# A change to a kernel

A Trainium2 kernel in raw Bass. Each change is traced through the code before it is run; then its result is given, and at the end why.

## The inputs

From the reference program:

~~~python
kernel_name = 'mk_macaron_d1_jaxref_r4_6ec191'
_drawn_inputs = setup_inputs
def setup_inputs(seed: int=0):
    np.random.seed(seed)
    _w = jnp.asarray
    def _L0_attn_setup():
        import jax, jax.numpy as jnp
        import numpy as np
        import math
        D_MODEL = 256
        NUM_HEADS = 16
        HEAD_DIM = D_MODEL // NUM_HEADS
        key = jax.random.key(seed)
        k_x, k_qkv, k_o = jax.random.split(key, 3)
        B, S = (2, 512)
        x = jax.random.normal(k_x, (B, S, D_MODEL), dtype=jnp.float32)
        sigma_qkv = math.sqrt(2.0 / (D_MODEL + 3 * D_MODEL))
        w_qkv = jax.random.truncated_normal(k_qkv, -3.0, 3.0, (3 * D_MODEL, D_MODEL), dtype=jnp.float32) * sigma_qkv
        sigma_o = math.sqrt(2.0 / (D_MODEL + D_MODEL))
        w_out = jax.random.truncated_normal(k_o, -3.0, 3.0, (D_MODEL, D_MODEL), dtype=jnp.float32) * sigma_o
        return {'x': x, 'w_qkv': w_qkv, 'w_out': w_out}
    _L0_attn_in = _L0_attn_setup()
    def _L0_ffn_setup():
        import jax, jax.numpy as jnp
        import numpy as np
        K = 2
        key = jax.random.key(seed)
        ks = jax.random.split(key, 9)
        B, S, D, O, E = (4, 256, 256, 256, 8)
        sc = 0.02
        return {'x': jax.random.normal(ks[0], (B, S, D), dtype=jnp.float32), 'gate_w': jax.random.normal(ks[1], (D, E), dtype=jnp.float32) * sc, 'gate_b': jax.random.normal(ks[2], (E,), dtype=jnp.float32) * sc, 'w1': jax.random.normal(ks[3], (E, D, O), dtype=jnp.float32) * sc, 'b1': jax.random.normal(ks[4], (E, O), dtype=jnp.float32) * sc, 'w2': jax.random.normal(ks[5], (E, O, O), dtype=jnp.float32) * sc, 'b2': jax.random.normal(ks[6], (E, O), dtype=jnp.float32) * sc, 'w3': jax.random.normal(ks[7], (E, O, O), dtype=jnp.float32) * sc, 'b3': jax.random.normal(ks[8], (E, O), dtype=jnp.float32) * sc}
    _L0_ffn_in = _L0_ffn_setup()
    _d = {'L0_attn_x': _L0_attn_in['x'], 'L0_attn_w_qkv': _L0_attn_in['w_qkv'], 'L0_attn_w_out': _L0_attn_in['w_out'], 'L0_ffn_gate_w': _L0_ffn_in['gate_w'], 'L0_ffn_gate_b': _L0_ffn_in['gate_b'], 'L0_ffn_w1': _L0_ffn_in['w1'], 'L0_ffn_b1': _L0_ffn_in['b1'], 'L0_ffn_w2': _L0_ffn_in['w2'], 'L0_ffn_b2': _L0_ffn_in['b2'], 'L0_ffn_w3': _L0_ffn_in['w3'], 'L0_ffn_b3': _L0_ffn_in['b3']}
    _x0 = _d['L0_attn_x']
    _d['L0_attn_x'] = jax.random.normal(jax.random.fold_in(jax.random.key(seed), 1), (1, 4096, 256), dtype=_x0.dtype)
    del _x0
    return _d
def setup_inputs(seed=0):
    import zlib
    import numpy as np
    out = dict(_drawn_inputs(seed))
    spreads = {}
    factors = {'L0_ffn_gate_w': 8.0,
     'L0_ffn_gate_b': 8.0,
     'L0_ffn_w1': 8.0,
     'L0_ffn_b1': 8.0,
     'L0_ffn_w2': 8.0,
     'L0_ffn_b2': 8.0,
     'L0_ffn_w3': 8.0,
     'L0_ffn_b3': 8.0}
    for name, (base, spread) in spreads.items():
        noise = np.random.default_rng([zlib.crc32(name.encode()), seed]).standard_normal(out[name].shape)
        drawn = base * np.exp(spread * noise) if base else spread * noise
        out[name] = jnp.asarray(drawn.astype(out[name].dtype))
    for name, factor in factors.items():
        out[name] = (out[name] * factor).astype(out[name].dtype)
    return out
~~~

## The kernel

This version passes the check below. Parts that the changes do not touch are left out, as marked.

~~~python
from contextlib import ExitStack
import concourse.bass as bass
from concourse import mybir
F32 = mybir.dt.float32
BF16 = mybir.dt.bfloat16
U32 = mybir.dt.uint32
I32 = mybir.dt.int32
ALU = mybir.AluOpType
ACT = mybir.ActivationFunctionType
AX_X = mybir.AxisListType.X
REDUCE = bass.bass_isa.ReduceOp
P = 128
S = 4096
D = 256
NT = S // P
KD = D // P
H = 16
HD = D // H
E = 8
# ... lines 20 to 23 left out
TILE = 256
TS = TILE // P
CODE_0 = (127 + 7) * P
MAGIC = 1.5 * 2 ** 30
N_TILES = (TOP * S + E * (TILE - 1)) // TILE
N_SUB = N_TILES * TS
ROW = D + E
WROW = KD * D + KD
NXG = 3
W_RING = LAYERS + 1
# ... lines 34 to 41 stand in the diff
NJ = S // QB
TPJ = QB // P
K_PARTS = (3, 2, 1)
QK_ROWS = sum(K_PARTS) * HD
M_PARTS = 2
VW = HD + 1
S_BANKS = (0, 1, 2)
A_BANKS = (3, 4, 6, 7)
H_BANKS = (3, 6, 7)
ACC_BANK = 5
WORK = 10368
P_RING = 14
SPLIT_BF, SPLIT_F = 5, 3
LEAD = 44 * QB
MAX_RING = 4
PV_LAG, PV_PAUSE, FINISH_LAG, DIVIDE_LAG = 5, 2, 3, 2
GRID = 32
MAX_ROW_LAG = 4
LOAD_PIECES = [(part, c, half) for part in range(len(K_PARTS)) for c in range(2) for half in range(2)]
LOAD_FIRST, LOAD_EVERY = 24, 5
# ... lines 62 to 72 left out
ROUTE = ["logits", "col_max", "shifted", "col_sum", "inv_sum", "probs"]
# ... lines 74 to 160 left out
        self.eng, self.had = eng, {}
    def wait_ge(self, sem, value):
        if value > self.had.get(sem.name, 0):
            self.eng.wait_ge(sem, value)
            self.had[sem.name] = value
class Signals:
    def __init__(self, nc, ctx):
        def one(name):
            return ctx.enter_context(nc.semaphore(name))
# ... lines 170 to 177 stand in the diff
        self.stored = one("stored")
# ... lines 179 to 185 stand in the diff
        self.chosen_tr, self.chosen_copy = many("chosen_tr", 2), many("chosen_copied", 2)
        self.slot = [many(f"slot_loaded{f}_", NXG) for f in range(2)]
        self.staged, self.xt, self.xt_copy = many("staged", 2), many("tile_tr", 2), many("tile_copied", 2)
        self.w_col, self.w_tr, self.w_row = many("weight_col", 2), many("weight_tr", 2), many("weight_row", 2)
        self.layer = [many(f"layer_mm{f}_", LAYERS) for f in range(2)]
        self.relu_a, self.relu_v = many("relu_by_scalar", 2), many("relu_by_vector", 2)
        self.weighted, self.v_part = many("weighted", 2), many("v_partial", 2)
        self.v_tr, self.v_rows, self.v_mm, self.v_half = (many("v_tr", 2), many("v_rows", 2), many("v_mm", 2),
                                                          many("v_half", 2))
        self.combined, self.x_added = many("combined", 2), many("x_added", 2)
        self.proj, self.part1, self.rest1 = one("proj_mm"), one("part1"), one("rest1")
        self.part2, self.part3 = one("part2"), one("part3")
        self.parts_stored = many("parts_stored", SPLIT_BF)
        self.v_proj, self.v_copy, self.ones = one("v_proj_mm"), one("v_copied"), one("ones_set")
        self.stack, self.stack_ones = many("stack_loaded", 2), one("stack_ones")
        self.first_stack = many("first_stack_block", NJ)
        self.a_full, self.a_done = one("a_full"), one("a_done")
        self.s_full, self.s_done = one("s_full"), one("s_done")
        self.neg_max, self.max_parts = one("neg_max"), one("max_parts")
        self.max_row = many("max_row", MAX_RING)
        self.causal, self.divided = one("causal_zeros"), one("divided")
        self.recip = one("recip")
        self.pv, self.acc = one("pv"), one("acc_copied")
        self.heads_tr, self.heads_copy = one("heads_tr"), one("heads_copied")
        self.out_mm, self.attended = one("out_mm"), one("x_attended")
def macaron_block(nc, x_in, w_qkv_t, w_out_t, gate_w, gate_b, w1, w2, w3, bias_cols, out):
    with ExitStack() as ctx:
        sig = Signals(nc, ctx)
        def sb(name, shape, dt=F32):
            return ctx.enter_context(nc.sbuf_tensor(name, shape, dt))
        x_res = sb("x_res", [P, NT, D])
        rows = sb("rows", [P, NT, ROW])
        feat = sb("feat", [P, KD, S])
        phase = sb("phase", [P, E * LAYERS * WROW])
        work = sb("work", [P, WORK])
        ident = sb("ident", [P, P])
        ident_bf = sb("ident_bf", [P, P], BF16)
        stats = sb("stats", [P, NT, 6])
        mean_var = sb("mean_var", [P, NT, 2])
# ... lines 225 to 231 stand in the diff
        parts_dram = nc.dram_tensor("qk_parts", (2, 3, D, S), BF16).ap()
        mask_bf = sb("mask_bf", [P, P], BF16)
        before = sb("before", [P, P], BF16)
        ones_bf = sb("ones_bf", [P, P], BF16)
        zeros_bf = sb("zeros_bf", [P, QB], BF16)
        carry = sb("carry", [P, E, NT])
        lo_ids = sb("lo_ids", [P, P], BF16)
        hi_ids = sb("hi_ids", [P, N_SUB], BF16)
# ... lines 240 to 250 left out
        def fcarve(n):
            fat[0] += n
            return feat[:, 1, fat[0] - n:fat[0]]
        logits = fcarve(NT * E).rearrange("p (i e) -> p i e", e=E)
# ... lines 255 to 262 left out
        small = sb("small", [P, 12, NT])
        per_expert = sb("per_expert", [P, 12, E])
        code = sb("code", [P, N_SUB])
        row_no_f = sb("row_no_f", [P, N_SUB])
        row_no = sb("row_no", [P, N_SUB], U32)
        tile_exp = sb("tile_exp", [P, N_TILES])
        tile_exp_i = sb("tile_exp_i", [P, N_TILES], I32)
        tile_hot = sb("tile_hot", [P, 2, E])
        tile_hots = sb("tile_hots", [P, V_ROWS])
        v_part = sb("v_part", [P, KD, N_TILES])
# ... lines 273 to 278 stand in the diff
            assert wat[0] <= WORK
            return work[:, wat[0] - n:wat[0]]
        experts = phase[:, :].rearrange("p (e l w) -> p e l w", e=E, l=LAYERS)
        x_slot = carve(NXG * TS * ROW).rearrange("p (b u r) -> p b u r", b=NXG, u=TS)
        staged = carve(2 * LAYERS * WROW).rearrange("p (b l w) -> p b l w", b=2, l=LAYERS)
        acts = carve(3 * 2 * KD * TILE).rearrange("p (l b k s) -> p l b k s", l=3, b=2, k=KD)
        weighted = carve(2 * KD * TILE).rearrange("p (b m s) -> p b m s", b=2, m=KD)
# ... lines 286 to 290 left out
        chosen_t = feat[0:V_ROWS, 0, S // 2:S].bitcast(BF16)
# ... lines 292 to 309 left out
        p_ring = feat[:, :, :].rearrange("p k s -> p (k s)")[:, 0:P_RING * QB].rearrange("p (r s) -> p r s", r=P_RING)
# ... lines 311 to 323 left out
        s_places, s_steps, S_ALL = bank_places()
        last_score = last_scores()
        pv_at = pv_places()
        def s_bank(what, n):
            return bank[S_BANKS[s_places[what, n][0] % len(S_BANKS)]]
        def value_of(what, n):
            return s_places[what, n][1]
# ... lines 331 to 337 stand in the diff
            need = Waits(eng)
            def const(ins):
                ins.then_inc(sig.const, 1)
                n_const[0] += 1
            def after():
                need.wait_ge(sig.const, n_const[0])
            def triangle(t, value, op, fill):
                after()
                const(eng.memset(t, value))
                after()
# ... lines 348 to 353 stand in the diff
            after()
            const(eng.memset(ones_bf[:, :], 1.0))
            after()
            const(eng.memset(zeros_bf[:, :], 0.0))
            zeros_at[0] = n_const[0]
            after()
            const(eng.memset(carry[:, :, :], 1.0))
            after()
            const(eng.memset(carry[:, :, 0:1], 0.0))
            def iota(t, pattern, mult=0, base=0):
                whole = work[:, 0:t.shape[1]].bitcast(I32)
                after()
                const(eng.iota(whole, pattern=pattern, base=base, channel_multiplier=mult))
                after()
                const(eng.tensor_copy(t[:, :], whole))
# ... lines 369 to 371 left out
            const(eng.iota(token_code_bits[:, :], pattern=[[P, NT]], base=CODE_0, channel_multiplier=1))
            after()
            const(eng.tensor_copy(work[:, 0:NT], token_code_bits[:, :]))
            after()
            const(eng.tensor_scalar(work[:, NT:2 * NT], work[:, 0:NT], 2.0 ** 16, None, ALU.mult))
            after()
            const(eng.tensor_copy(token_code_bits[:, :], work[:, NT:2 * NT]))
            after()
            const(eng.tensor_copy(code_bf[:, :], token_code))
# ... lines 381 to 386 left out
            const(eng.memset(ones_e[:, :], 1.0))
            after()
            const(eng.memset(tile_hots[:, :], 0.0))
            def pe_col(n):
                return per_expert[:, n, :]
            def route(f):
# ... lines 393 to 398 left out
                need.wait_ge(sig.routed[f], ROUTED["col_max"])
                eng.partition_all_reduce(pe_col(1), pe_col(0), P, REDUCE.max).then_inc(sig.reduced[f], 1)
                need.wait_ge(sig.routed[f], ROUTED["col_sum"])
                eng.partition_all_reduce(pe_col(3), pe_col(2), P, REDUCE.add).then_inc(sig.reduced[f], 1)
            def load_tile(f, j):
                if j >= N_TILES:
                    return
                need.wait_ge(sig.routed[f], ROUTED["row_no"])
                need.wait_ge(sig.zero, 32)
                need.wait_ge(sig.table[f], 16 * GROUPS)
                need.wait_ge(sig.xt[f], 4 * (j - NXG + 1))
                need.wait_ge(sig.w_col[f], 3 * (j - NXG + 1))
                for u in range(TS):
                    n = j * TS + u
                    eng.indirect_dma_start(
                        out=x_slot[:, j % NXG, u, :], out_offset=None, in_=table[f],
# ... lines 415 to 437 left out
            def attention():
# ... lines 439 to 447 left out
                for what, n in attention_steps():
# ... lines 449 to 460 left out
                    elif what == "probs":
                        h, j, t = B_ITEMS[n]
                        lo = (t - TPJ * j) * P
                        if lo >= 0:
                            need.wait_ge(sig.s_done, value_of("probs", n))
# ... lines 466 to 480 left out
        def _(eng):
            need = Waits(eng)
            x_rows = x_in.rearrange("(i p) d -> p i d", p=P)
# ... lines 484 to 492 left out
            def store_table(f):
                need.wait_ge(sig.routed[f], ROUTED["weights"])
                for g in range(GROUPS):
                    eng.dma_start(table[f][1:S + 1, :].rearrange("(i p) r -> p i r", p=P)[:, g * GRP:(g + 1) * GRP, :],
                                  rows[:, g * GRP:(g + 1) * GRP, :]).then_inc(sig.table[f], 16)
# ... lines 498 to 505 left out
            def load_first_stack(sc):
# ... lines 507 to 510 left out
                need.wait_ge(sig.weighted[0], KD * N_TILES)
                need.wait_ge(sig.v_part[0], KD * N_TILES)
                block = slice(sc * QB, (sc + 1) * QB)
                r = 0
                for part, count in enumerate(K_PARTS):
                    q_rows = parts_dram[0, part, 0:HD, block].unsqueeze(0).to_broadcast([count, HD, QB])
                    k_rows = parts_dram[1, 0:count, 0:HD, block]
                    for c, src in enumerate((q_rows, k_rows)):
# ... lines 519 to 528 stand in the diff
                if n % 2 == 0 and n >= 4:
                    load_first_stack(n // 2 - 2)
            load_first_stack(NJ - 2)
            load_first_stack(NJ - 1)
            for what, n in attention_steps():
                if what == "end_chunk":
                    store_parts(n)
                elif what == "max_row":
                    h, j = UNITS[n]
                    b = n % MAX_RING
                    need.wait_ge(sig.s_done, value_of("max_row", n))
# ... lines 540 to 547 left out
            load_experts(1)
            store_table(1)
            for g in range(GROUPS):
                need.wait_ge(sig.x_added[1], (g + 1) * GRP // 2)
                eng.dma_start(out_rows[:, g * GRP:(g + 1) * GRP, :],
                              x_res[:, g * GRP:(g + 1) * GRP, :]).then_inc(sig.stored, 16)
            need.wait_ge(sig.stored, 16 * GROUPS)
            eng.nop()
# ... lines 556 to 569 stand in the diff
                eng.activation(rstd[:, 1, a:b], rstd[:, 0, a:b], ACT.Sqrt).then_inc(sig.sqrt[n], 1)
            def copy_feat(n, g):
                a, b = g * LN_GRP[n], (g + 1) * LN_GRP[n]
                if n == 1:
                    need.wait_ge(sig.combined[0], 2 * b - NT)
                if n == 2:
                    need.wait_ge(sig.out_mm, b * KD)
                for i0 in range(a, b, 4):
                    for k in range(KD):
                        m = i0 // 4 * KD + k
# ... lines 580 to 585 stand in the diff
                groups = NT // LN_GRP[n]
# ... lines 587 to 596 stand in the diff
                need.wait_ge(sig.routed[f], ROUTED["shifted"])
                eng.activation(probs[:, :, :], logits[:, :, :], ACT.Exp).then_inc(sig.gexp[f], 1)
                need.wait_ge(sig.routed[f], ROUTED["chosen"])
                if f == 1:
                    need.wait_ge(sig.s_full, S_ALL)
# ... lines 602 to 608 stand in the diff
                                   ACT.Copy).then_inc(sig.chosen_copy[f], 1)
            def tiles(f):
                need.wait_ge(sig.inverse[f], TOP * NT)
                if f == 1:
                    need.wait_ge(sig.pv, PV_ALL)
                for n in range(N_TILES + LAYERS):
                    j = n - 3
                    if 0 <= j < N_TILES:
# ... lines 617 to 621 left out
                    if j < N_TILES:
                        need.wait_ge(sig.xt[f], 4 * (j + 1))
                        need.wait_ge(sig.layer[f][0], j - 1)
                        eng.activation(acts[:, 0, j % 2].rearrange("p k s -> p (k s)"), bank[0][:, :],
                                       ACT.Copy).then_inc(sig.xt_copy[f], 1)
                        need.wait_ge(sig.w_tr[f], TS * (j + 1))
                        need.wait_ge(sig.weighted[f], KD * (j - W_RING + 1))
                        eng.activation(w_row[:, j % W_RING], bank[1][:, 0:TILE], ACT.Copy).then_inc(sig.w_row[f], 1)
# ... lines 630 to 637 left out
            def part1(n, projected):
# ... lines 639 to 642 left out
                eng.activation(split_bf[b][:, 0], projected[:, :], ACT.Copy).then_inc(sig.part1, 1)
            def part2(n):
                need.wait_ge(sig.rest1, n + 1)
                eng.activation(split_bf[n % SPLIT_BF][:, 1], split_f[n % SPLIT_F], ACT.Copy).then_inc(sig.part2, 1)
            def set_stack_ones():
# ... lines 648 to 651 left out
                for b in range(2):
                    eng.activation(stack[QK_ROWS:QK_ROWS + M_PARTS, b, 1, :].rearrange("p (a s) -> p a s", s=P),
                                   bc(ones_bf[QK_ROWS:QK_ROWS + M_PARTS, :], 1, [M_PARTS, S // P, P]),
                                   ACT.Copy).then_inc(sig.stack_ones, 1)
            def project(g):
                for n in range(2 * g, 2 * g + 2):
                    for i in (2 * n, 2 * n + 1):
                        need.wait_ge(sig.v_proj, KD * (i + 1))
                        need.wait_ge(sig.staged[0], len(STAGES))
                        eng.activation(v_aug[:, i, :, 0:HD], bank[6 + i % 2][:, 0:D].rearrange("p (h d) -> p h d", h=H),
                                       ACT.Copy).then_inc(sig.v_copy, 1)
# ... lines 663 to 665 left out
            def attention():
                part2(EARLY_CHUNKS - 1)
                for what, n in attention_steps():
# ... lines 669 to 672 left out
                    elif what == "probs":
# ... lines 674 to 678 left out
                        eng.activation(p_ring[:, n % P_RING, lo:QB], s_bank("probs", n)[:, lo:QB], ACT.Exp,
                                       scale=HD ** -0.5).then_inc(sig.s_done, 1)
                    elif what == "max_row":
                        need.wait_ge(sig.s_full, value_of("max_row", n))
                        need.wait_ge(sig.max_row[n % MAX_RING], 16 * M_PARTS * (n // MAX_RING))
                        eng.activation(max_rows[0:M_PARTS * TPJ, n % MAX_RING, :],
                                       s_bank("max_row", n)[0:M_PARTS * TPJ, 0:P], ACT.Copy).then_inc(sig.s_done, 1)
                    elif what == "finish":
                        need.wait_ge(sig.s_full, value_of("finish", n))
                        need.wait_ge(sig.divided, n - 1)
                        eng.activation(sums[:, n % 2].rearrange("p i w -> p (i w)"),
                                       s_bank("finish", n)[:, 0:TPJ * VW], ACT.Copy).then_inc(sig.s_done, 1)
                    elif what == "acc":
# ... lines 692 to 694 left out
                        eng.activation(acc_sb[:, n % 2, :], bank[ACC_BANK][:, 0:P], ACT.Copy).then_inc(sig.acc, 1)
            def copy_heads(n):
                need.wait_ge(sig.pv, PV_ALL)
                need.wait_ge(sig.s_full, S_ALL)
                for k in range(KD):
                    m = n * KD + k
                    need.wait_ge(sig.heads_tr, 4 * (m + 1))
                    eng.activation(feat[:, k, 4 * n * P:4 * (n + 1) * P], bank[H_BANKS[m % len(H_BANKS)]][:, :],
                                   ACT.Copy).then_inc(sig.heads_copy, 1)
            def attended(g):
                for n in range(2 * g, 2 * g + 2):
                    if n == 0:
# ... lines 707 to 713 stand in the diff
            layer_norm(1, nothing, project)
            attention()
            layer_norm(2, attended, nothing)
            route(1)
            tiles(1)
        @block.tensor
# ... lines 720 to 726 stand in the diff
                        need.wait_ge(sig.feat[n], m - 1)
                        if n == 1:
                            need.wait_ge(sig.xt_copy[0], N_TILES)
                            need.wait_ge(sig.w_row[0], N_TILES)
                        if n == 2:
                            need.wait_ge(sig.s_done, S_ALL)
                        for i in range(i0, i0 + 4):
# ... lines 734 to 761 stand in the diff
                eng.matmul(bank[5][:, 0:NT * E], before[:, :], flat, start=True, stop=True).then_inc(sig.counted[f], 1)
                eng.matmul(bank[6][:, 0:NT * E], ones_bf[:, :], flat, start=True, stop=True).then_inc(sig.counted[f], 1)
                need.wait_ge(sig.chosen_wide[f], 1)
                for m in range(NT // 4):
                    need.wait_ge(sig.feat[2 * f], KD * NT // 4)
                    need.wait_ge(sig.chosen_copy[f], m - 1)
                    for i in range(4 * m, 4 * m + 4):
                        eng.matmul(bank[m % 2][0:V_ROWS, (i - 4 * m) * P:(i - 4 * m + 1) * P], chosen_wide[:, i, :],
# ... lines 770 to 774 left out
            def layer(f, j, l):
# ... lines 776 to 779 left out
                if l == 0:
                    need.wait_ge(sig.xt_copy[f], j + 1)
                    need.wait_ge(sig.relu_a[f], KD * j)
                    need.wait_ge(sig.routed[f], ROUTED["logits"])
# ... lines 784 to 789 left out
                for m in range(KD):
                    for k in range(KD):
                        mm = eng.matmul(bank[bk][:, m * TILE:(m + 1) * TILE],
                                        staged[:, b, l, k * D + m * P:k * D + (m + 1) * P], acts[:, l, b, k],
                                        start=(k == 0), stop=(k == KD - 1))
                mm.then_inc(sig.layer[f][l], 1)
            def transpose_tile(f, j):
# ... lines 797 to 799 left out
                for u in range(TS):
                    for k in range(KD):
                        eng.transpose(bank[0][:, k * TILE + u * P:k * TILE + (u + 1) * P],
                                      x_slot[:, j % NXG, u, k * P:(k + 1) * P], ident[:, :]).then_inc(sig.xt[f], 1)
            def transpose_weight(f, j):
                need.wait_ge(sig.w_col[f], 3 * (j + 1))
                need.wait_ge(sig.w_row[f], j)
                for u in range(TS):
                    eng.transpose(bank[1][:, u * P:(u + 1) * P], w_wide[:, j % 2, u],
                                  ident[:, :]).then_inc(sig.w_tr[f], 1)
            def tiles(f):
# ... lines 811 to 819 left out
                need.wait_ge(sig.routed[f], ROUTED["position"])
                for m in range(KD):
                    eng.transpose(bank[5][0:N_TILES, m * P:(m + 1) * P], v_part[:, m, :],
                                  ident[:, :]).then_inc(sig.v_tr[f], 1)
                need.wait_ge(sig.v_rows[f], 1)
                need.wait_ge(sig.routed[f], ROUTED["tile_hot"])
# ... lines 826 to 837 left out
            def chunk(n, out):
                ob, sc = CHUNKS[n]
                for k in range(KD):
                    eng.matmul(out[:, :], w_qkv_sb[:, k, ob * P:(ob + 1) * P], feat[:, k, sc * QB:(sc + 1) * QB],
                               start=(k == 0), stop=(k == KD - 1)).then_inc(sig.proj, 1)
            def project(g):
                need.wait_ge(sig.attw, 32)
                need.wait_ge(sig.feat[1], KD * (g + 1))
                need.wait_ge(sig.routed[0], ROUTED["code"])
                need.wait_ge(sig.relu_a[0], KD * N_TILES)
                need.wait_ge(sig.relu_v[0], KD * N_TILES)
                for n in range(2 * g, 2 * g + 2):
                    for i in (2 * n, 2 * n + 1):
                        need.wait_ge(sig.v_copy, i - 1)
                        for k in range(KD):
                            eng.matmul(bank[6 + i % 2][:, 0:D], feat[:, k, i * P:(i + 1) * P],
                                       w_qkv_sb[:, k, 2 * D:3 * D], start=(k == 0),
# ... lines 855 to 863 left out
            def pv(n):
# ... lines 865 to 870 left out
                else:
                    need.wait_ge(sig.s_done, value_of("probs", n))
                for g in range(max(t - TPJ * j, 0), TPJ):
                    mm = eng.matmul(bank[ACC_BANK][GRID * g:GRID * g + VW, 0:P], v_aug[:, t, h, :],
                                    p_ring[:, n % P_RING, g * P:(g + 1) * P], start=(t == 0),
                                    stop=(t == TPJ * j + g))
                mm.then_inc(sig.pv, 1)
            def by_groups(out, width, left, right, start=True, stop=True):
                for g in range(TPJ):
                    mm = eng.matmul(out[GRID * g:GRID * (g + 1), width], left[:, GRID * g:GRID * (g + 1)], right,
                                    start=start, stop=stop)
                return mm
            def s_free(what, n):
                place = s_places[what, n][0]
                if place < len(S_BANKS):
                    need.wait_ge(sig.rest1, EARLY_CHUNKS)
                    need.wait_ge(sig.feat[1], KD * NT // 4)
                elif s_steps[place - len(S_BANKS)][0] == "begin_chunk":
                    need.wait_ge(sig.rest1, s_steps[place - len(S_BANKS)][1] + 1)
                else:
                    need.wait_ge(sig.s_done, value_of(*s_steps[place - len(S_BANKS)]))
            def attention():
                need.wait_ge(sig.v_copy, NT)
                need.wait_ge(sig.x_added[0], NT // 2)
                eng.matmul(bank[ACC_BANK][:, 0:P], zeros_bf[:, 0:P], zeros_bf[:, 0:P], start=True,
                           stop=True).then_inc(sig.pv, 1)
                for what, n in attention_steps():
                    if what == "begin_chunk":
                        need.wait_ge(sig.feat[1], KD * NT // 4)
                        s_free("begin_chunk", n)
                        chunk(n, s_bank("begin_chunk", n))
                    elif what == "scores":
# ... lines 903 to 908 left out
                        if i == DIAGONAL:
# ... lines 910 to 917 left out
                            for g in range(TPJ):
                                lo, hi = GRID * g, GRID * (g + 1)
                                for part, last in ((slice(lo, hi), g == TPJ - 1), (slice(hi, P), True)):
                                    if part.start < P:
                                        mm = eng.matmul(tiles[lo:hi, :, part], ident_bf[:, lo:hi],
                                                        bc(mask_bf[:, part], 1, [P, TPJ, part.stop - part.start]),
                                                        start=False, stop=last)
                        else:
                            q0 = (TPJ * j + i) * P
                            mm = by_groups(out, slice(0, hi - lo), stack[0:QK_ROWS, h % 2, 0, q0:q0 + P],
                                           stack[0:QK_ROWS, h % 2, 1, lo:hi])
                        mm.then_inc(sig.a_full, 1)
# ... lines 930 to 948 left out
                    elif what == "finish":
                        need.wait_ge(sig.acc, n + 1)
                        s_free("finish", n)
                        by_groups(s_bank("finish", n), slice(0, TPJ * VW), acc_sb[:, n % 2, :],
                                  ident[:, :].rearrange("p (c w) -> p c w", c=TPJ)[:, :, 0:VW],
                                  ).then_inc(sig.s_full, 1)
            def transpose_heads(n):
                need.wait_ge(sig.a_done, len(A_ITEMS))
                need.wait_ge(sig.divided, len(UNITS))
                for k in range(KD):
                    m = n * KD + k
                    need.wait_ge(sig.heads_copy, m - len(H_BANKS) + 1)
                    for i in range(4 * n, 4 * n + 4):
                        eng.transpose(bank[H_BANKS[m % len(H_BANKS)]][:, (i - 4 * n) * P:(i - 4 * n + 1) * P],
                                      rows[:, i, k * P:(k + 1) * P], ident[:, :]).then_inc(sig.heads_tr, 1)
            def attended(g):
                for n in range(2 * g, 2 * g + 2):
# ... lines 966 to 969 left out
                    for i2 in range(4 * n, 4 * n + 4, 2):
                        need.wait_ge(sig.heads_copy, KD * (n + 1))
                        need.wait_ge(sig.acc, len(UNITS))
                        need.wait_ge(sig.attended, i2 // 2 - 1)
                        bk = 4 + i2 // 2 % 2
                        for i in (i2, i2 + 1):
                            for k in range(KD):
# ... lines 977 to 988 stand in the diff
                combine(1, g)
        @block.vector
        def _(eng):
            need = Waits(eng)
            def statistics(n, g):
                a, b = g * LN_GRP[n], (g + 1) * LN_GRP[n]
                tiles = range(a, b)
                for i in tiles:
                    if n == 0:
                        need.wait_ge(sig.x_loaded[g], 16)
                    elif n == 1:
                        need.wait_ge(sig.x_added[0], i // 2 + 1)
                    else:
                        need.wait_ge(sig.attended, i // 2 + 1)
                    eng.bn_stats(stats[:, i, :], x_res[:, i, :]).then_inc(sig.stat[n], 1)
                need.wait_ge(sig.stat[n], b)
                for i in tiles:
                    eng.bn_aggr(mean_var[:, i, :], stats[:, i, :]).then_inc(sig.mv[n], 1)
                need.wait_ge(sig.mv[n], b)
                eng.tensor_scalar(rstd[:, 0, a:b], mean_var[:, a:b, 1], EPS, None, ALU.add).then_inc(sig.eps[n], 1)
            def normalise(n, g):
                a, b = g * LN_GRP[n], (g + 1) * LN_GRP[n]
                need.wait_ge(sig.sqrt[n], g + 1)
                eng.reciprocal(rstd[:, 0, a:b], rstd[:, 1, a:b]).then_inc(sig.rstd[n], 1)
                need.wait_ge(sig.rstd[n], g + 1)
                if n == 1:
                    need.wait_ge(sig.table[0], 16 * GROUPS)
                if n == 2:
                    need.wait_ge(sig.heads_tr, 4 * KD * 2 * (g + 1))
# ... lines 1018 to 1023 stand in the diff
                normalise(n, 0)
                groups = NT // LN_GRP[n]
                for g in range(groups):
                    if g + 1 < groups:
                        add(g + 1)
                        statistics(n, g + 1)
                        normalise(n, g + 1)
                    consume(g)
            def nothing(g):
                return
            def pe_col(n):
                return per_expert[:, n, :]
            def route(f):
                done = [0]
                def step(name, ins):
                    done[0] += 1
                    assert ROUTED[name] == done[0]
                    ins.then_inc(sig.routed[f], 1)
                def prev():
# ... lines 1043 to 1051 stand in the diff
                need.wait_ge(sig.reduced[f], 1)
                prev()
                step("shifted", eng.tensor_tensor(logits[:, :, :], logits[:, :, :], bc(pe_col(1), 1, PNE),
                                                  ALU.subtract))
                need.wait_ge(sig.gexp[f], 1)
                prev()
                step("col_sum", eng.tensor_reduce(pe_col(2), by_expert(probs[:, :, :]), AX_X, ALU.add))
                need.wait_ge(sig.reduced[f], 2)
# ... lines 1060 to 1063 left out
                need.wait_ge(sig.const, n_const[0])
                left = probs
                for c in range(TOP):
                    top, rank = small[:, 2 * c, :], small[:, 2 * c + 1, :]
# ... lines 1068 to 1088 left out
                step("weights", eng.tensor_tensor(rows[:, :, D:ROW], chosen[:, :, :], probs[:, :, :], ALU.mult))
# ... lines 1090 to 1118 left out
                slot, rounded, hi, lo = small[:, 4:4 + TOP, :], small[:, 4 + TOP:4 + 2 * TOP, :], digits[:, 0], digits[:, 1]
# ... lines 1120 to 1174 left out
            def stage(f, j, l):
                if not 0 <= j < N_TILES:
                    return
                need.wait_ge(sig.routed[f], ROUTED["tile_exp_i"])
# ... lines 1179 to 1190 left out
            def widen_weight(f, j):
                b = j % 2
                need.wait_ge(sig.slot[f][j % NXG], 32 * (j // NXG + 1))
                need.wait_ge(sig.routed[f], ROUTED["tile_mask"])
                eng.tensor_tensor(w_pick[:, b], x_slot[:, j % NXG, :, D:ROW],
# ... lines 1196 to 1217 left out
            def tiles(f):
# ... lines 1219 to 1232 left out
                v, rest, mid = v_half[:, 0, :], v_rest, v_half[:, 1, :]
# ... lines 1234 to 1243 left out
            def add_pair(i2, bk, signal):
                eng.tensor_tensor(x_res[:, i2:i2 + 2, :], x_res[:, i2:i2 + 2, :],
# ... lines 1246 to 1250 left out
            def attended(g):
                for i2 in range(g * GRP, (g + 1) * GRP, 2):
                    need.wait_ge(sig.out_mm, KD * (i2 + 2))
                    add_pair(i2, 4 + i2 // 2 % 2, sig.attended)
# ... lines 1255 to 1263 left out
            def attention():
                rest1(EARLY_CHUNKS - 1, bank[2 + (EARLY_CHUNKS - 1) % 2])
                for what, n in attention_steps():
# ... lines 1267 to 1279 left out
                                              ALU.max).then_inc(sig.a_done, 1)
                    elif what == "unit_max":
                        h, j = UNITS[n]
                        need.wait_ge(sig.a_done, last_score[n] + 1)
                        need.wait_ge(sig.max_parts, 2 * (n - MAX_RING + 1))
                        eng.tensor_reduce(neg_max[:, n % MAX_RING, :], maxima[:, h % 2, j], AX_X, ALU.max,
                                          negate=True).then_inc(sig.neg_max, 1)
                    elif what == "divide":
# ... lines 1288 to 1294 stand in the diff
            attention()
            layer_norm(2, attended, nothing)
            route(1)
            tiles(1)
            for g in range(GROUPS):
                combine(1, g)
def bank_places():
    places, value, by_place = {}, 0, []
# ... lines 1303 to 1317 left out
def kernel(**inputs):
# ... lines 1319 to 1322 left out
    arrays = {
        "x": given["L0_attn_x"].reshape(S, D),
        "w_qkv_t": given["L0_attn_w_qkv"].T,
        "w_out_t": given["L0_attn_w_out"].T,
    }
    for name in ("gate_w", "gate_b", "w1", "w2", "w3"):
# ... lines 1329 to 1338 left out
~~~

## The check

Each version is built for the chip and then run in the instruction-level simulator with its race detector on. The run must end, and the outputs must be finite and agree with the reference within bounds. A version can fail by a data race, a semaphore race, a deadlock, NaN or inf, wrong values, a read of memory that it has not written, or a refusal by the build. The simulator fills memory that was never written with NaN and refuses most reads of bytes that still belong to an earlier tile.

## Change 1, to the kernel above

~~~diff
--- before.py
+++ after.py
@@ -34,8 +34,10 @@
 HOTS = 16
 GRP = 8
 GROUPS = NT // GRP
-LN_GRP = (GRP, 4, GRP)
+LN_GRP = (4, 4, GRP)
 COMBINE_GRP = (LN_GRP[1], GRP)
+GATE_TILES, GATE_W = 4, 32
+GATES = NT // GATE_TILES
 V_PARTS, V_STEP = 3, 32
 V_ROWS = V_PARTS * V_STEP
 QB = 512
@@ -170,8 +172,8 @@
         def many(name, count):
             return [one(f"{name}{i}") for i in range(count)]
         self.const = one("constants")
-        self.x_loaded = many("x_loaded", GROUPS)
-        self.small = one("small_loads")
+        self.x_loaded = many("x_loaded", NT // LN_GRP[0])
+        self.gate_pad, self.small = one("gate_padded"), one("small_loads")
         self.attw = one("attention_weights")
         self.zero = one("zero_rows_stored")
         self.experts = many("experts_loaded", 2)
@@ -179,7 +181,8 @@
         self.stat, self.mv, self.eps = many("bn_stats", 3), many("mean_var", 3), many("var_eps", 3)
         self.sqrt, self.rstd, self.normed = many("sqrt", 3), many("rstd", 3), many("normed", 3)
         self.tr, self.feat = many("transposed", 3), many("feat_copied", 3)
-        self.gate, self.routed, self.gexp = many("gate_mm", 2), many("routed", 2), many("gate_exp", 2)
+        self.gate_t, self.gate_copy, self.gate = many("gate_mm", 2), many("gate_copied", 2), many("gate_logits", 2)
+        self.routed, self.gexp = many("routed", 2), many("gate_exp", 2)
         self.reduced, self.counted, self.inverse = many("all_reduced", 2), many("count_mm", 2), many("inverse_mm", 2)
         self.table, self.ids, self.hots = many("table_stored", 2), many("ids_widened", 2), many("hots", 2)
         self.chosen_wide = many("chosen_wide", 2)
@@ -225,7 +228,7 @@
         rstd = sb("rstd", [P, 2, NT])
         w_qkv_sb = sb("w_qkv_sb", [P, KD, 3 * D])
         w_out_sb = sb("w_out_sb", [P, KD, D])
-        gate_w_sb = sb("gate_w_sb", [P, KD, E])
+        gate_w_sb = sb("gate_w_sb", [P, KD, GATE_W])
         gate_b_sb = sb("gate_b_sb", [P, E])
         bank = [ctx.enter_context(nc.psum_tensor(f"bank{i}", [P, QB], F32)) for i in range(8)]
         table = [nc.dram_tensor(f"token_table{f}", (S + 1, ROW), F32).ap() for f in range(2)]
@@ -273,6 +276,7 @@
         v_rows = sb("v_rows", [P, D])
         v_half = sb("v_half", [P, 2, D], BF16)
         v_rest = sb("v_rest", [P, D])
+        gate_t = v_rest[:, :].rearrange("p (b s) -> p b s", b=2)
         wat = [0]
         def carve(n):
             wat[0] += n
@@ -331,7 +335,7 @@
         def head_read(h):
             return value_of("probs", PER_HEAD * (h + 1) - 1) if h >= 0 else 0
         n_const = [0]
-        zeros_at = [0]
+        ident_at, zeros_at = [0], [0]
         block = ctx.enter_context(nc.Block())
         @block.gpsimd
         def _(eng):
@@ -348,6 +352,7 @@
                 const(eng.affine_select(out=t, in_=t, compare_op=op, fill=fill, base=0, pattern=[[-1, P]],
                                         channel_multiplier=1))
             triangle(ident[:, :], 0.0, ALU.not_equal, 1.0)
+            ident_at[0] = n_const[0]
             triangle(ident_bf[:, :], 0.0, ALU.not_equal, 1.0)
             triangle(mask_bf[:, :], 0.0, ALU.is_ge, NEG)
             triangle(before[:, :], 0.0, ALU.is_ge, 1.0)
@@ -519,10 +524,14 @@
                         eng.dma_start(stack[r * HD:(r + count) * HD, 0, c, block],
                                       src).then_inc(sig.first_stack[sc], 16)
                     r += count
-            for g in range(GROUPS):
-                eng.dma_start(x_res[:, g * GRP:(g + 1) * GRP, :],
-                              x_rows[:, g * GRP:(g + 1) * GRP, :]).then_inc(sig.x_loaded[g], 16)
+            for g in range(NT // LN_GRP[0]):
+                a, b = g * LN_GRP[0], (g + 1) * LN_GRP[0]
+                if g == 1:
+                    need.wait_ge(sig.const, ident_at[0])
+                eng.dma_start(x_res[:, a:b, :], x_rows[:, a:b, :]).then_inc(sig.x_loaded[g], 16)
             load_experts(0)
+            eng.dma_start(w_qkv_sb[:, :, :], w_qkv_t.rearrange("(k p) o -> p k o", p=P)).then_inc(sig.attw, 16)
+            eng.dma_start(w_out_sb[:, :, :], w_out_t.rearrange("(k p) o -> p k o", p=P)).then_inc(sig.attw, 16)
             store_table(0)
             for n in range(EARLY_CHUNKS):
                 store_parts(n)
@@ -556,14 +565,14 @@
         @block.scalar
         def _(eng):
             need = Waits(eng)
-            eng.dma_start(gate_w_sb[:, :, :], gate_w.rearrange("(k p) e -> p k e", p=P)).then_inc(sig.small, 16)
             eng.dma_start(gate_b_sb[:, :], gate_b.partition_broadcast(P)).then_inc(sig.small, 16)
-            eng.dma_start(w_qkv_sb[:, :, :], w_qkv_t.rearrange("(k p) o -> p k o", p=P)).then_inc(sig.attw, 16)
-            eng.dma_start(w_out_sb[:, :, :], w_out_t.rearrange("(k p) o -> p k o", p=P)).then_inc(sig.attw, 16)
-            need.wait_ge(sig.const, zeros_at[0])
-            for f in range(2):
-                eng.dma_start(table[f][0:1, :].rearrange("o (a b) -> (o a) b", a=2),
-                              zeros_bf[:, :].bitcast(F32)[0:2, 0:ROW // 2]).then_inc(sig.zero, 16)
+            need.wait_ge(sig.gate_pad, 1)
+            eng.dma_start(gate_w_sb[:, :, 0:E], gate_w.rearrange("(k p) e -> p k e", p=P)).then_inc(sig.small, 16)
+            def store_zero_rows():
+                need.wait_ge(sig.const, zeros_at[0])
+                for f in range(2):
+                    eng.dma_start(table[f][0:1, :].rearrange("o (a b) -> (o a) b", a=2),
+                                  zeros_bf[:, :].bitcast(F32)[0:2, 0:ROW // 2]).then_inc(sig.zero, 16)
             def sqrt_of(n, g):
                 a, b = g * LN_GRP[n], (g + 1) * LN_GRP[n]
                 need.wait_ge(sig.eps[n], g + 1)
@@ -580,6 +589,20 @@
                         need.wait_ge(sig.tr[n], 4 * (m + 1))
                         eng.activation(feat[:, k, i0 * P:(i0 + 4) * P], bank[k][:, :],
                                        ACT.Copy).then_inc(sig.feat[n], 1)
+            def copy_gate(f, m):
+                need.wait_ge(sig.gate_t[f], m + 1)
+                need.wait_ge(sig.gate[f], m - 1)
+                eng.activation(gate_t[:, m % 2, :], bank[2][:, m % 2 * P:(m % 2 + 1) * P],
+                               ACT.Copy).then_inc(sig.gate_copy[f], 1)
+            def first_norm():
+                sqrt_of(0, 0)
+                for m in range(GATES):
+                    if m + 1 < GATES:
+                        sqrt_of(0, m + 1)
+                    copy_feat(0, m)
+                    if m:
+                        copy_gate(0, m - 1)
+                copy_gate(0, GATES - 1)
             def layer_norm(n, add, consume):
                 add(0)
                 sqrt_of(n, 0)
@@ -587,10 +610,16 @@
                 for g in range(groups):
                     if g + 1 < groups:
                         add(g + 1)
+                    if n == 2 and g:
+                        copy_gate(1, 2 * g - 2)
+                        copy_gate(1, 2 * g - 1)
                     copy_feat(n, g)
                     if g + 1 < groups:
                         sqrt_of(n, g + 1)
                     consume(g)
+                if n == 2:
+                    copy_gate(1, GATES - 2)
+                    copy_gate(1, GATES - 1)
             def nothing(g):
                 return
             def route(f):
@@ -602,7 +631,7 @@
                     need.wait_ge(sig.divided, len(UNITS))
                 eng.activation(chosen_wide.rearrange("p i (c e) -> p i c e", e=E),
                                bc(chosen[:, :, :], 2, [P, NT, V_ROWS // E, E]), ACT.Copy).then_inc(sig.chosen_wide[f], 1)
-                need.wait_ge(sig.gate[f], NT * KD)
+                need.wait_ge(sig.gate[f], GATES)
                 for m in range(NT // 4):
                     need.wait_ge(sig.chosen_tr[f], 4 * (m + 1))
                     eng.activation(chosen_t[:, 4 * m * P:4 * (m + 1) * P], bank[m % 2][0:V_ROWS, :],
@@ -707,7 +736,8 @@
                         copy_heads(0)
                     if n + 1 < NT // 4:
                         copy_heads(n + 1)
-            layer_norm(0, nothing, nothing)
+            first_norm()
+            store_zero_rows()
             route(0)
             tiles(0)
             set_stack_ones()
@@ -720,7 +750,7 @@
         def _(eng):
             need = Waits(eng)
             def transpose_rows(n, g):
-                need.wait_ge(sig.const, n_const[0])
+                need.wait_ge(sig.const, ident_at[0])
                 for i0 in range(g * LN_GRP[n], (g + 1) * LN_GRP[n], 4):
                     for k in range(KD):
                         m = i0 // 4 * KD + k
@@ -734,28 +764,60 @@
                             need.wait_ge(sig.normed[n], i + 1)
                             eng.transpose(bank[k][:, (i - i0) * P:(i - i0 + 1) * P], rows[:, i, k * P:(k + 1) * P],
                                           ident[:, :]).then_inc(sig.tr[n], 1)
+            def gate(f, m):
+                need.wait_ge(sig.small, 32)
+                need.wait_ge(sig.feat[2 * f], KD * (m + 1))
+                need.wait_ge(sig.gate_copy[f], m - 1)
+                if f == 1:
+                    need.wait_ge(sig.s_done, S_ALL)
+                for k in range(KD):
+                    for g in range(GATE_TILES):
+                        i = GATE_TILES * m + g
+                        mm = eng.matmul(bank[2][GATE_W * g:GATE_W * (g + 1), m % 2 * P:(m % 2 + 1) * P],
+                                        gate_w_sb[:, k, :], feat[:, k, i * P:(i + 1) * P], start=(k == 0),
+                                        stop=(k == KD - 1))
+                mm.then_inc(sig.gate_t[f], 1)
+            def gate_rows(f, m):
+                need.wait_ge(sig.gate_copy[f], m + 1)
+                width = GATE_TILES * E
+                eng.matmul(bank[2][:, 2 * P + m * width:2 * P + (m + 1) * width], gate_t[:, m % 2, :],
+                           ident[:, :].rearrange("p (c w) -> p c w", c=GATE_TILES)[:, :, 0:E], start=True,
+                           stop=True).then_inc(sig.gate[f], 1)
+            def first_norm():
+                for m in range(GATES):
+                    transpose_rows(0, m)
+                    if m:
+                        gate(0, m - 1)
+                    if m > 1:
+                        gate_rows(0, m - 2)
+                gate_rows(0, GATES - 2)
+                gate(0, GATES - 1)
+                gate_rows(0, GATES - 1)
             def layer_norm(n, add, consume):
                 add(0)
                 groups = NT // LN_GRP[n]
                 for g in range(groups):
                     if g + 1 < groups:
                         add(g + 1)
+                    if n == 2 and g:
+                        gate(1, 2 * g - 2)
+                        gate(1, 2 * g - 1)
                     transpose_rows(n, g)
+                    if n == 2 and g:
+                        gate_rows(1, 2 * g - 2)
+                        gate_rows(1, 2 * g - 1)
                     consume(g)
+                if n == 2:
+                    gate(1, GATES - 2)
+                    gate(1, GATES - 1)
+                    gate_rows(1, GATES - 2)
+                    gate_rows(1, GATES - 1)
             def nothing(g):
                 return
-            def gate(f, g):
-                need.wait_ge(sig.small, 32)
-                need.wait_ge(sig.feat[2 * f], 2 * KD * (g + 1))
-                if f == 1:
-                    need.wait_ge(sig.s_done, S_ALL)
-                for i in range(g * GRP, (g + 1) * GRP):
-                    for k in range(KD):
-                        eng.matmul(bank[2][:, i * E:(i + 1) * E], feat[:, k, i * P:(i + 1) * P], gate_w_sb[:, k, :],
-                                   start=(k == 0), stop=(k == KD - 1)).then_inc(sig.gate[f], 1)
             def route(f):
                 flat = chosen_bf[:, :, :].rearrange("p i e -> p (i e)")
                 need.wait_ge(sig.routed[f], ROUTED["chosen_bf"])
+                need.wait_ge(sig.const, n_const[0])
                 if f == 1:
                     need.wait_ge(sig.attended, NT // 2)
                     need.wait_ge(sig.heads_copy, KD * NT // 4)
@@ -977,12 +1039,12 @@
                                 eng.matmul(bank[bk][:, (i - i2) * D:(i - i2 + 1) * D], feat[:, k, i * P:(i + 1) * P],
                                            w_out_sb[:, k, :], start=(k == 0),
                                            stop=(k == KD - 1)).then_inc(sig.out_mm, 1)
-            layer_norm(0, nothing, lambda g: gate(0, g))
+            first_norm()
             route(0)
             tiles(0)
             layer_norm(1, lambda g: combine(0, g), project)
             attention()
-            layer_norm(2, attended, lambda g: gate(1, g))
+            layer_norm(2, attended, nothing)
             route(1)
             tiles(1)
             for g in range(GROUPS):
@@ -1018,6 +1080,12 @@
                 for i in range(a, b):
                     eng.tensor_scalar(rows[:, i, 0:D], x_res[:, i, :], mean_var[:, i, 0:1], rstd[:, 0, i:i + 1],
                                       ALU.subtract, ALU.mult).then_inc(sig.normed[n], 1)
+            def first_norm():
+                statistics(0, 0)
+                for g in range(GATES):
+                    if g + 1 < GATES:
+                        statistics(0, g + 1)
+                    normalise(0, g)
             def layer_norm(n, add, consume):
                 add(0)
                 statistics(n, 0)
@@ -1043,9 +1111,9 @@
                     need.wait_ge(sig.routed[f], done[0])
                 def by_expert(ap):
                     return ap.rearrange("p i e -> p e i")
-                need.wait_ge(sig.gate[f], NT * KD)
+                need.wait_ge(sig.gate[f], GATES)
                 step("logits", eng.tensor_tensor(
-                    logits[:, :, :], bank[2][:, 0:NT * E].rearrange("p (i e) -> p i e", e=E),
+                    logits[:, :, :], bank[2][:, 2 * P:2 * P + NT * E].rearrange("p (i e) -> p i e", e=E),
                     bc(gate_b_sb[:, :], 1, PNE), ALU.add))
                 prev()
                 step("col_max", eng.tensor_reduce(pe_col(0), by_expert(logits[:, :, :]), AX_X, ALU.max))
@@ -1288,7 +1356,8 @@
                         need.wait_ge(sig.s_done, value_of("finish", n))
                         need.wait_ge(sig.divided, n - 1)
                         eng.reciprocal(recip[:, n % 2, :], sums[:, n % 2, :, HD]).then_inc(sig.recip, 1)
-            layer_norm(0, nothing, nothing)
+            eng.memset(gate_w_sb[:, :, :], 0.0).then_inc(sig.gate_pad, 1)
+            first_norm()
             route(0)
             tiles(0)
             layer_norm(1, lambda g: combine(0, g), project)
~~~

### Trace

1. The hunks in order.
- `LN_GRP[0]` becomes 4; `GATE_TILES, GATE_W = 4, 32`; `GATES = 8`.
- `x_loaded` gets 8 semaphores; new `gate_pad`, `gate_t`, `gate_copy`; `gate` now counts to 8.
- `gate_w_sb` grows to [128, 2, 32].
- `gate_t` is `v_rest` viewed as [128, 2, 128].
- `ident_at` records the `const` count after `ident`.
- Sync: x loads in 8 groups of 4; the `w_qkv_sb`, `w_out_sb` loads move here, still on `attw`.
- Scalar: `gate_w` load waits `gate_pad`; zero rows move into `store_zero_rows`.
- Scalar: `copy_gate` reads `bank[2]` columns 0:128 or 128:256; `first_norm`; `copy_gate(1, ·)` in `layer_norm(2)`; route waits `gate >= 8`.
- Tensor: `transpose_rows` waits `ident_at`; `gate` writes `bank[2]` columns 0:256; `gate_rows` writes columns 256:512; route waits all constants.
- Vector: `first_norm`; logits read from `bank[2]` columns 256:512; memset of `gate_w_sb`.

2. Padding. Vector memsets all of `gate_w_sb` and increments `gate_pad`. Scalar waits `gate_pad, 1` before the DMA into `[:, :, 0:E]`. `gate` waits `small, 32`, which both loads must fill. Columns 8:32 hold zeros, ordered through that chain.

3. Constants. `transpose_rows` uses only `ident`, complete at `ident_at[0]` since `after()` serialises the chain. `before` and `ones_bf` in tensor route are covered by the added `need.wait_ge(sig.const, n_const[0])`. Sync waits on `const` at g = 1, which GPSIMD supplies with no dependence on sync. `store_zero_rows` keeps its wait on `zeros_at`, and `load_tile` still waits `zero, 32`. `project` waits `attw, 32` for both weight loads.

4. Values. `gate`: lhsT `gate_w_sb[:, k, :]` is [128, 32], rhs [128, 128], output partitions 32g:32g+32, columns of half m % 2: row 32g+e holds expert e of tile 4m+g. `start=(k == 0)` clears bits in quadrant g only; the Trainium skill, "PSUM — Partial Sum Buffer", states that groups in different quadrants are independent, so k = 1 accumulates. `gate_rows`: output[t, c*8+e] = `gate_t`[32c+e, t], at column 256 + 32m + 8c + e, which is tile i = 4m+c at offset 8i+e. The last, m = 7, ends at column 512. Vector's view `(i e)` matches. Its `start=True` clears bits over the whole bank, but it never falls between k = 0 and k = 1 of one `gate`, and data stays. The arithmetic holds.

5. Counts in `first_norm`. `tr[0]`: 8 per group; `copy_feat(0, m)` has one i0, indices 2m and 2m+1, waits 4(index+1): matches. `gate` waits `feat >= 2(m+1)`. `statistics(0, g)` waits `x_loaded[g]`, g up to 7. Vector runs statistics(g+1) before normalise(g): `rstd[:, 0]` slices differ by group. Does the cross-engine order cycle? Tensor: T0, T1, G0, T2, G1, R0, T3, G2, R1, …, T7, G6, R5, R6, G7, R7. Scalar: s0, s1, F0, s2, F1, C0, s3, F2, C1, …, F7, C6, C7. G0 needs F0; C0 needs G0; R0 needs C0; G2 needs F2 and C0; C2 needs G2 and `gate >= 1` (R0). T3's second half needs `feat >= 6` (F2), which precedes C1 on scalar. R6 needs C6, which follows F7, which needs T7, already issued. C7 needs G7 and R5. Every wait points to earlier work; no cycle.

6. Slot reuse by address. G(m) overwrites half m % 2 after `gate_copy >= m - 1`, that is C(m-2). C(m) overwrites `gate_t[:, m % 2]` after `gate >= m - 1`, that is R(m-2), the last reader. R(m) reads after `gate_copy >= m + 1`. By byte address all is ordered.

7. By bank. All three regions are in `bank[2]`, 512 fp32 columns, one 2 KiB bank. `copy_gate` reads all 128 partitions. Question: can the tensor engine write the bank while scalar reads it?
- C0 waits `gate_t >= 1` and `gate >= -1`, and reads columns 0:128. G1 waits `feat >= 4` (F1) and `gate_copy >= 0`, which is no wait, then writes columns 128:256 in all four quadrants. On scalar C0 directly follows F1. So F1's increment releases G1 at about the moment scalar begins C0. G1 does not wait for C0, and C0 does not wait for G1.
- Middle: C3 reads columns 128:256 after G3 and R1. R2 follows G3 on tensor, waits only C2, and writes columns 320:352. G4 waits F4 and C2. Neither is ordered with C3.
- Last: C6 is ordered before R6 and so before G7, but R5 waits only C5 and is unordered with C6. C7 reads after G7; R6 precedes G7 in the matmul order, and R7 waits C7, so that trip is clean.

The same PSUM page states that two engines on one bank and quadrant at once collide even on disjoint columns, and that guarding goes by bank and quadrant rather than by address. The passing code had only tensor writes to `bank[2]` until vector's read after `gate >= NT * KD`. The change creates unordered write and read pairs on nearly every trip, from C0 against G1 onward. This is a PSUM bank conflict.

8. `layer_norm(2)`. Tensor at g = 1: G0, G1, transposes, R0, R1. Scalar: C0, C1, `copy_feat(2, 1)`. G0 needs `feat[2] >= 2`, G1 `>= 4`, both from group 0 (4 copies). C0 reads half 0 after G0 while G1, with no wait on C0, writes half 1: the conflict of step 7 again. At g = 2, G2 needs C0, C2 needs R0, R0 follows transposes of group 1, which need `feat >= m - 1` from `copy_feat(2, 1)` after C1. No cycle. Tail: C6 needs R4, issued at g = 3; R6 needs C6. It ends.

9. `gate_t` over `v_rest`. For f = 0, the later vector writes follow `gate >= 8` in route. For f = 1, the uses of `v_rest` in `tiles(0)` are left out. `bank[2]` against attention: `gate` keeps `s_done, S_ALL`; vector's `rest1` read of the bank is in omitted lines.

10. Legality. Output starts at partitions 0, 32, 64, 96 with 32 columns of weights, as the tile-position rule requires; operands are fp32 in SBUF; the strided `ident` view is 32 columns. The memset and the Copy activation from PSUM to SBUF are ordinary. SBUF grows by 2 × 24 × 4 = 192 bytes a partition and semaphores by 4 + 1 + 4 = 9; neither total can be formed from the printed lines.

11. Weighing. Values, counts and address-level reuse all close, and no deadlock appears. The fault found is the unordered scalar read of `bank[2]` in `copy_gate(0, 0)` against the tensor write in `gate(0, 1)`, repeated on later trips and in the second gate. It arises in the first layer norm, ahead of anything else. The doubt is whether the detector judges by bank rather than by bytes; the check names bank conflicts among its races. The forecast is a data race.

Verdict before the run: it fails with a data race (chance of passing: 17 in 100).

### Result

The version failed with a data race.

~~~text
PsumBankConflict: PSUM bank conflict (core 0): PE WRITE(bank2) and the earlier Activation READ(bank2) both use PSUM bank 2, partitions 0-31, and nothing orders them: the earlier instruction is Activation instruction #10 and engine PE is only synchronized with Activation instructions through #9.
Prior Instruction I-3595 : ACT Activation wait:S[gate_mm0]>=1 out=[dt.float32@v_rest_set:[[256, 128], [1, 128]]] in=[dt.float32@bank2_set:[[512, 128], [1, 128]], 0, 1, 0] func=ActivationFunctionType.Copy  update:S[gate_copied0]++1
Current Instruction I-11925 :  PE Matmult out=[dt.float32@bank2_set+128:[[512, 32], [1, 128]]] in=[dt.float32@feat_set+512:[[8192, 128], [1, 128]], dt.float32@gate_w_sb_set:[[64, 128], [1, 32]]] start_tensor_calc=True stop_tensor_calc=False tile_size=(128, 32) tile_position=(0, 0) 
~~~

## Trying a fix

Step 7 found this: I-3595, Activation instruction #10, is `copy_gate(0, 0)`; I-11925, at `bank2_set+128` and `feat_set+512`, is `gate(0, 1)`. After each `gate`, its copy must finish before any PE write to that bank; `layer_norm(2)`, step 8, needs the same order.

~~~diff
--- before.py
+++ after.py
@@ -787,8 +787,8 @@
                 for m in range(GATES):
                     transpose_rows(0, m)
+                    if m > 1:
+                        gate_rows(0, m - 2)
                     if m:
                         gate(0, m - 1)
-                    if m > 1:
-                        gate_rows(0, m - 2)
                 gate_rows(0, GATES - 2)
                 gate(0, GATES - 1)
@@ -802,14 +802,14 @@
                     if n == 2 and g:
                         gate(1, 2 * g - 2)
+                        gate_rows(1, 2 * g - 2)
                         gate(1, 2 * g - 1)
                     transpose_rows(n, g)
                     if n == 2 and g:
-                        gate_rows(1, 2 * g - 2)
                         gate_rows(1, 2 * g - 1)
                     consume(g)
                 if n == 2:
                     gate(1, GATES - 2)
+                    gate_rows(1, GATES - 2)
                     gate(1, GATES - 1)
-                    gate_rows(1, GATES - 2)
                     gate_rows(1, GATES - 1)
             def nothing(g):
~~~

Every `gate(f, m)` now follows `gate_rows(f, m - 1)`, whose wait for `gate_copy >= m` covers all earlier copies. Between a `gate` and its copy the tensor engine writes no part of `bank[2]`. Each copy still waits only for a `gate` and rows already issued, so no cycle forms, and counts and sizes stay as they were. The remaining risk is a second fault in left-out lines, such as constants no longer ready before the first transposes. Chance of passing: 83 in 100.

The patched version passed the check.

The pass confirms order, not timing, and not behaviour on a chip, where the patched version was not run. The patch cures the fault. It gives up overlap between a copy and the next `gate`, so the halves of `bank[2]` and `gate_t` no longer buffer. The cause's "must finish before any PE write" is too strong: a copy may instead wait for that write. The `layer_norm(2)` hunks were not tested alone.

## Why change 1 failed

The rule comes from the Trainium skill, "PSUM — Partial Sum Buffer": two engines that access one bank and quadrant at once collide, whatever the columns. On a chip an overlap in time raises `PSUM_COLLISION` and can corrupt the read. Before the change no such overlap was possible in the gate: its single read of `bank[2]`, by the vector engine, waited for all `NT * KD` gate matmuls.

The trace in hindsight. The forecast was right, and step 7 decided it, naming the reported pair. One statement is false: step 11 says that the check names bank conflicts among its races, but the text of the check lists only a data race and a semaphore race and does not mention banks. The result settles the doubt of step 11: the detector judges by bank and partitions.

The further conflicts named, `gate_rows` or `gate` against `copy_gate` (R2 and G4 with C3, R5 with C6) and step 8's C0 against G1 for f = 1, were not run alone; the patched version has none of them. Step 9 rested on left-out lines (users of `v_rest`, the body of `rest1`), and step 10 left its totals open; the patched version keeps those lines and the same sizes, which answers them for the check only.

To carry over. When a change lets engines share one PSUM bank, as with two halves of matmul output, check that each access by TensorE, ScalarE or VectorE, read or write, is ordered against every access by another of these engines to that bank and quadrant, not only against accesses to its own columns.
